# A change to a kernel

A Trainium2 kernel in raw Bass. Each change is traced through the code before it is run; then its result is given, and at the end why.

## The inputs

From the reference program:

~~~python
kernel_name = 'mk_flamingo_gated_d2_seqx_r8_eb0f34'
~~~

The reference program's inputs, by name, type and shape:

~~~text
x: float32 [64, 64, 256]
ctx_1024: float32 [64, 64, 128]
fside_BxSx2_0: float32 [64, 64, 2]
mask_BxS2_bf1: bool [64, 64]
g_xattn: float32 [2]
g_ffn: float32 [2]
L0_xattn_Wq: float32 [256, 256]
L0_xattn_Wkv: float32 [128, 512]
L0_xattn_Wout: float32 [256, 256]
L0_xattn_bout: float32 [256]
L0_ffn_router_weight: float32 [8, 256]
L0_ffn_gate_up_proj: float32 [8, 352, 256]
L0_ffn_down_proj: float32 [8, 256, 176]
L0_ffn_sh_gate_w: float32 [704, 256]
L0_ffn_sh_up_w: float32 [704, 256]
L0_ffn_sh_down_w: float32 [256, 704]
L0_ffn_shared_gate_w: float32 [1, 256]
L1_xattn_Wq: float32 [256, 2048]
L1_xattn_Wk: float32 [128, 1024]
L1_xattn_Wv: float32 [128, 1024]
L1_xattn_Wo: float32 [2048, 256]
L1_ffn_Wg1: float32 [8, 256]
L1_ffn_Wg2: float32 [8, 8]
L1_ffn_Wup: float32 [8, 128, 256]
L1_ffn_bup: float32 [8, 128]
L1_ffn_Wdown: float32 [8, 256, 128]
L1_ffn_bdown: float32 [8, 256]
~~~

## The kernel

This version passes the check below. Parts that the changes do not touch are left out, as marked.

~~~python
import concourse.bass as bass
from concourse import mybir
from contextlib import ExitStack
import numpy as np
F32 = mybir.dt.float32
FR = mybir.dt.float32r
I32 = mybir.dt.int32
U32 = mybir.dt.uint32
U8 = mybir.dt.uint8
ALU = mybir.AluOpType
ACT = mybir.ActivationFunctionType
AX_X = mybir.AxisListType.X
P = 128
ds = bass.ds
B, S, D = 64, 64, 256
CD = 128
T = B * S
NT = T // P
KT = D // P
H0, HD0 = 32, 8
HG = 4
H1, G1 = 16, 8
# ... lines 23 to 33 left out
START = 4
NA = 16
NF = 8
FT = NT // NF
# ... lines 38 to 40 left out
TOP = 2
NJ = TOP * NT + E - 1
# ... lines 43 to 71 left out
    def done(self, ins):
        ins.then_inc(self.sem, 1)
        self.n += 1
        return self.value()
# ... lines 76 to 79 left out
    def wait(self, value=None):
        self.eng.wait_ge(self.sem, self.value() if value is None else value)
def build(nc, a, out):
    with ExitStack() as ctx:
# ... lines 84 to 87 left out
        class Region:
            def __init__(self, at):
                self.at = self.last = at
            def take(self, name, *shape, dtype=F32, over=False):
                n = int(np.prod(shape))
                at = self.last if over else self.at
                t = nc.alloc_sbuf_tensor_at(name, [P, n], dtype, offset=FIRST + 4 * at)
                self.last, self.at = at, max(self.at, at + -(-n // 8) * 8)
                assert self.at <= WORDS, (name, self.at, WORDS)
                v = t[:, :]
                if len(shape) == 1:
                    return v
                names = "abcdef"[:len(shape)]
                return v.rearrange(f"p ({' '.join(names)}) -> p {' '.join(names)}",
                                   **{k: m for k, m in zip(names, shape)})
            def split(self, name, *shape):
                raw = self.take(name + "_raw", *shape)
                lo = self.take(name + "_lo", *shape, dtype=FR, over=True)
                return self.take(name + "_hi", *shape, dtype=FR), lo, raw
            def halves(self, name, *shape):
                return self.take(name + "_hi", *shape, dtype=FR), self.take(name + "_lo", *shape, dtype=FR)
# ... lines 109 to 126 left out
        wts = keep.take("wts", TOP, NT)
# ... lines 128 to 140 left out
        m_hi, m_lo = w1.halves("m", H1, KT, P)
        n_hi, n_lo = w1.halves("n", H1, D)
# ... lines 143 to 146 left out
        mrow = w1.take("mrow", 4 * S, dtype=FR)
        ones_raw = w1.take("ones_raw", P)
        ones = w1.take("ones", P, dtype=FR)
# ... lines 150 to 213 left out
        early = r.at
# ... lines 215 to 228 left out
        f0["own"] = r.take("f0_own", TOP, NT, E)
        assert r.at <= wide + W0N + DOWN0 + SHARED * D
        r = Region(local)
        xg = [r.take(f"xg{n}", D) for n in range(NX)]
        ys = [r.take(f"ys{n}", D) for n in range(NY)]
        r = Region(local + 2 * FT * D)
        xgh, xgl = zip(*(r.halves(f"xg_T{n}", KT, P) for n in range(2)))
        hgh, hgl = zip(*(r.halves(f"hg_T{n}", 2, P) for n in range(2)))
        assert r.at <= local + 2 * FT * D + 2 * KT * FT * P
        r = Region(early)
        q1_raw = r.take("q1_raw", H1, D)
        k1_raw = r.take("k1_raw", G1, CD)
        v1_raw = r.take("v1_raw", G1, CD)
        assert r.at <= f0_end
        r = Region(local + TOP * D)
        o1_raw = r.take("o1_raw", H1, D)
        assert r.at <= early
        r = Region(local)
        xn_b = r.take("xn_b", 2, D)
        yg = xn_b
        xh_b, xl_b = r.halves("xT_b", KT, 2 * P)
        qT = r.take("qT", 4, H1, S)
# ... lines 251 to 257 stand in the diff
        bank = [ctx.enter_context(nc.psum_tensor(f"bank{n}", [P, 512], F32)) for n in range(8)]
        tab = {k: nc.dram_tensor(f"{k}_table", (16, NT * S), F32).ap() for k in ("cos", "sin")}
        biases = nc.dram_tensor("mask_biases", (1, B * S), F32).ap()
        xs_dram = nc.dram_tensor("sorted_x", (ROWS, D), F32).ap()
        ys_dram = nc.dram_tensor("sorted_y", (NJ * P, D), F32).ap()
        names = """x0_loaded x1_loaded x2_loaded x3_loaded const_loaded w0x_loaded w0f_loaded tables_stored tables_loaded
# ... lines 264 to 267 left out
        sel0_loaded sel1_loaded sel1_cast sel_cleared bd_cleared w1_loaded o1_loaded m_psum m_copied n_psum n_copied w0_split w1_split rw_split
        mask_ready biases_stored valid_psum
        b_xn_ready b_xnT_psum b_xh_ready b_xl_ready b_ctx_loaded b_cx_loaded b_q_psum b_q_ready b_cxh b_cxl b_scores b_centred
        b_exp b_recip b_probs b_pT_psum b_pTh b_pTl b_o_psum b_oTh b_oTl b_y_psum b_resid b_mrow
# ... lines 272 to 276 left out
        x_stored0 x_stored1 x_stored2 y_gathered c_added""".split()
# ... lines 278 to 294 left out
        def start(eng, name):
            for n in started[name].split():
                for ph in ("f1",) if n.startswith("f_") else (None,):
                    eng.sem_inc(s[n if ph is None else ph + n[1:]], START)
# ... lines 299 to 302 left out
        def _(sp):
            sp.sem_inc(s["w0f_loaded"], 16)
# ... lines 305 to 323 left out
            for k, dst in (("cos", cosT), ("sin", sinT)):
                for b in range(2):
                    sp.dma_start(dst[64 * b:64 * b + 64, :, :].rearrange("p t c -> p (t c)"),
                                 tab[k][8 * b:8 * b + 8, :].unsqueeze(0).broadcast_to([8, 8, NT * S])).then_inc(
                        s["tables_loaded"], 16)
            sp.wait_ge(s["zeros_ready"], 3)
            with sp.Fori(0, NA) as i:
                sp.wait_ge(s["a_v_psum"], START + i)
                sp.dma_start(ctxT_a.rearrange("p a b -> p (a b)"), a["ctxT"][:, ds(i * 256, 256)]).then_inc(s["a_ctx_loaded"], 16)
                sp.wait_ge(s["w0f_loaded"], i * 16 + 16)
                sp.dma_start(w0_raw[:, ds(i * (W0N // NA), W0N // NA)], a["w0"][:, ds(i * (W0N // NA), W0N // NA)]).then_inc(
                    s["w0f_loaded"], 16)
                sp.dma_start(xs_dram.rearrange("r d -> (r d)")[ds(i * (ROWS * D // NA), ROWS * D // NA)].rearrange(
                    "(p r c) -> p r c", p=P, c=CLEAR), zeros.unsqueeze(1).broadcast_to([P, REPEAT, CLEAR])).then_inc(s["rows_cleared"], 16)
# ... lines 338 to 351 left out
            def load_rows(j):
# ... lines 353 to 355 left out
                sp.dma_start(xg[j % NX], xs_dram[ds(row, P), :]).then_inc(s[f"x{j % NX}_loaded"], 16)
            def store_rows(j):
                sp.wait_ge(s["x_y_ready"], j + 1)
                sp.dma_start(ys_dram[j * P:(j + 1) * P, :], ys[j % NY]).then_inc(s[f"x_stored{j % NY}"], 16)
# ... lines 360 to 369 left out
            for n in range(2):
                sp.wait_ge(s[f"rows_moved{n}"], 16 * TOP * FT * NF // 2)
# ... lines 372 to 383 left out
            sp.dma_start(o1_raw.rearrange("p k n -> p (k n)"), a["wo1"]).then_inc(s["o1_loaded"], 16)
            sp.dma_start(w1_raw, a["w1"]).then_inc(s["o1_loaded"], 16)
            sp.wait_ge(s["n_psum"], H1 // 2)
# ... lines 387 to 389 left out
            with sp.Fori(0, NA) as i:
                sp.wait_ge(s["b_scores"], START + i * 4)
                sp.dma_start(ctxT_b.rearrange("p a b -> p (a b)"), a["ctxT"][:, ds(i * 256, 256)]).then_inc(s["b_ctx_loaded"], 16)
                sp.dma_start(mrow_raw[0:1, :], biases[:, ds(i * 256, 256)]).then_inc(s["b_ctx_loaded"], 16)
                sp.wait_ge(s["b_o_psum"], START + i * 8)
                for half in range(2):
                    sp.dma_start(cx_raw[64 * half:64 * half + 64, :, :],
                                 a["ctx"][ds(i * 4, 4), :, :].rearrange("b k c -> k b c")).then_inc(s["b_cx_loaded"], 16)
# ... lines 398 to 403 left out
            with sp.Fori(0, NF) as i:
                sp.wait_ge(s["f1_resid"], START + i + 1)
                sp.dma_start(os_[:, ds(i * FT, FT), :], x[:, ds(i * FT, FT), :]).then_inc(s["out_stored"], 16)
# ... lines 407 to 410 left out
        def _(pe):
            start(pe, "tensor")
            def split3(dst, lhs, rhs, start, stop):
                (lh, ll), (rh, rl) = lhs, rhs
                pe.matmul(dst, lh, rh, start=start, stop=False, skip_group_check=True)
                pe.matmul(dst, ll, rh, start=False, stop=False, skip_group_check=True)
                return pe.matmul(dst, lh, rl, start=False, stop=stop, skip_group_check=True)
# ... lines 418 to 487 left out
            def late(i, t, lag, step, first):
# ... lines 489 to 519 left out
            def ffn(ph, f, chunks, hidden, gate, up, down, rows_last):
# ... lines 521 to 565 left out
                def spread(i, u, c):
# ... lines 567 to 572 left out
                    pe.matmul(bank[4][0:M, :], f["sel"][:, c, 0:M], f["cT"][u],
                              start=True, stop=True, skip_group_check=True).then_inc(s[f"{ph}_cb_psum"], 1)
# ... lines 575 to 726 left out
            def down_x0(j):
# ... lines 728 to 730 left out
                for h in range(2):
                    m = split3(bank[6 + j % 2][:, 0:D], (hgh[j % 2][0:HALF, h, :], hgl[j % 2][0:HALF, h, :]),
                               tuple(w[h][:, ds(held[j], 1), :].rearrange("p a n -> p (a n)") for w in (dn_hi, dn_lo)), h == 0, h == 1)
# ... lines 734 to 739 left out
            for j in range(NJ + 2):
# ... lines 741 to 744 left out
                expert_at(j + 1)
                if j == 1:
                    pe.wait_ge(s["g_resid"], NF)
                if 1 <= j < NJ + 1:
                    turn_h0(j - 1)
                if j >= 2:
# ... lines 751 to 773 stand in the diff
            pe.wait_ge(s["mask_ready"], 3)
            NB = 4
            def turn_x1(i, first=False):
                pe.wait_ge(s["b_xn_ready"], START + i + 1)
                if not first:
                    pe.wait_ge(s["b_pTh"], START + (i - 1) * NB)
                    pe.wait_ge(s["b_pTl"], START + (i - 1) * NB)
                trb = bank[2][:, :].rearrange("p (k t c) -> p k t c", k=KT, t=2)
                for t in range(2):
                    for k in range(KT):
                        m = pe.transpose(trb[:, k, t, :], xn_b[:, t, k * P:(k + 1) * P], ident)
                m.then_inc(s["b_xnT_psum"], 1)
            def queries1(i, c):
# ... lines 787 to 790 left out
                for u in range(2):
                    for k in range(KT):
                        m = split3(bank[6 + c % 2][:, u * 256:(u + 1) * 256], (m_hi[:, 2 * c + u, k, :], m_lo[:, 2 * c + u, k, :]),
                                   (xh_b[:, k, :], xl_b[:, k, :]), u == 0 and k == 0, k == KT - 1)
                m.then_inc(s["b_q_psum"], 1)
            def scores1(i, b):
                if b == 0:
                    pe.wait_ge(s["b_mrow"], START + i + 1)
# ... lines 799 to 806 stand in the diff
                                  ctxT_b[:, b, :], start=False, stop=(g == G1 - 1), skip_group_check=True)
                m.then_inc(s["b_scores"], 1)
            def turn_probs1(i, b, last):
                pe.wait_ge(s["b_probs"], START + i * NB + b + 1)
                pe.wait_ge(s["b_pTh"], START + i * NB + b)
                pe.wait_ge(s["b_pTl"], START + i * NB + b)
# ... lines 813 to 816 left out
                    m = pe.transpose(bank[2][:, j * P:(j + 1) * P],
                                     probs_b[b].rearrange("p g k -> p (g k)")[:, j * P:(j + 1) * P], ident)
                m.then_inc(s["b_pT_psum"], 1)
            def outputs1(i, b):
                pe.wait_ge(s["b_pTh"], START + i * NB + b + 1)
                pe.wait_ge(s["b_pTl"], START + i * NB + b + 1)
# ... lines 823 to 834 stand in the diff
                    pe.wait_ge(s["b_oTl"], START + i * NB * 2 + 4 * t + 4)
                    pe.wait_ge(s["b_resid"], START + i * 2 + t)
                for h in range(8 * half, 8 * half + 8):
                    j, par, u = h // 4, (h // 2) % 2, h % 2
                    m = split3(bank[3][:, 0:D], (oTh[:, t, j, par, u, :], oTl[:, t, j, par, u, :]),
                               (n_hi[:, h, :], n_lo[:, h, :]), h == 0, h == H1 - 1)
# ... lines 841 to 890 left out
        def _(act):
# ... lines 892 to 905 left out
            def xT_copy(i):
                act.wait_ge(s["a_xnT_psum"], START + i + 1)
                act.wait_ge(s["a_q_psum"], START + i)
                act.activation(xnT_a.rearrange("p k t c -> p (k t c)"), bank[7][:, :], ACT.Copy).then_inc(s["a_xnT_ready"], 1)
            def v_copy(i, t, first=False):
# ... lines 911 to 915 left out
                for par in range(2):
                    rows = slice(64 * par, 64 * par + 64)
                    act.activation(v_bd[rows, t, :, :, par, :].rearrange("p j b d -> p b j d"), vb[rows, t],
                                   ACT.Copy).then_inc(s["a_v_ready"], 1)
            def q_copy(i, t, first=False):
# ... lines 921 to 924 left out
                for b in range(2):
                    rows = slice(64 * b, 64 * b + 64)
                    act.activation(q_bd[rows, :, t, b, :], qs_a[rows, :, t, :], ACT.Copy).then_inc(s["a_q_ready"], 1)
            def pT_copy(i, n):
                act.wait_ge(s["a_pT_psum"], START + i * NS + n + 1)
                act.wait_ge(s["a_o_psum"], START + i * NS + n - 1)
                act.activation(pT_a[n % 2].rearrange("p j c -> p (j c)"), bank[2 + n % 2][:, :], ACT.Copy).then_inc(
                    s["a_pT_ready"], 1)
            def own(i, n):
                act.wait_ge(s["a_o_psum"], START + i * NS + n + 1)
                for b in range(2):
                    c = slice(64 * b, 64 * b + 64)
                    act.activation(oT_a[:, n // 4, n % 4, c], bank[4][:, c], ACT.Copy, scale=ownbatch[:, 64 * b:64 * b + 1]).then_inc(
                        s["a_oT_ready"], 1)
            def attend0(i, first=False, last=False):
                for t in range(NS + 5 if last else NS):
# ... lines 941 to 963 left out
                    if t == 5:
                        act.wait_ge(s["w0f_loaded"], i * 16 + 32)
                        act.activation(w0_hi[:, ds(i * WS, WS)], w0_raw[:, ds(i * WS, WS)], ACT.Copy).then_inc(s["w0_hi"], 1)
# ... lines 967 to 970 left out
            def ffn(ph, f, chunks, hidden, gated):
                last = {c: (hidden - c * P if (c + 1) * P > hidden else P) for c in range(chunks)}
                NL = E + 1 if gated else E
                def xT_high(i, u, k):
                    act.wait_ge(s[f"{ph}_xnT_psum"], START + i * KT + k + 1)
                    act.activation(f["xh"][u][:, k, :], bank[6][:, :], ACT.Copy).then_inc(s[f"{ph}_xh_ready"], 1)
                def logits_copy(i, u):
                    act.wait_ge(s[f"{ph}_logit_psum"], START + i + 1)
                    act.activation(f["lT"][0:NL, :], bank[6][0:NL, :], ACT.Copy if gated else ACT.Tanh).then_inc(
# ... lines 980 to 983 left out
                def weights_high(i, u):
                    act.wait_ge(s[f"{ph}_combT_psum"], START + i + 1)
                    act.activation(f["cT"][u][0:NL, :], bank[6][0:NL, :], ACT.Copy).then_inc(s[f"{ph}_cTh_ready"], 1)
# ... lines 987 to 992 left out
                def high(i, c):
# ... lines 994 to 996 left out
                    act.activation(f["hh"][c % 3][0:M, :], f["act"][c % 3][0:M, :], ACT.Copy).then_inc(
# ... lines 998 to 1024 left out
            def xh_g(i, k):
# ... lines 1026 to 1028 left out
                act.activation(f0["xh"][i % 2][:, k, :], bank[6][:, :], ACT.Copy).then_inc(s["g_xh_ready"], 1)
            def logits_g(i):
                act.wait_ge(s["g_logit_psum"], i + 1)
                act.activation(f0["lT"][0:E + 1, :], bank[6][0:E + 1, :], ACT.Copy).then_inc(s["g_logit_copied"], 1)
# ... lines 1033 to 1041 left out
            def high_g(i, c):
# ... lines 1043 to 1046 left out
                act.activation(f0["hh"][n % 3][0:M, :], f0["s"][n % 3][0:M, :], ACT.Copy).then_inc(s["g_hh_ready"], 1)
            def down_high(h):
                if h == 0:
                    act.wait_ge(s["dn_loaded"], 16 * DOWN_PIECES)
                act.activation(dn_hi[h], dn_raw[h], ACT.Copy).then_inc(s["dn_hi"], 1)
# ... lines 1052 to 1073 left out
            def xh_x0(j):
# ... lines 1075 to 1077 left out
                act.activation(xgh[j % 2].rearrange("p k t -> p (k t)"), bank[j % 2][:, 0:D], ACT.Copy).then_inc(s["x_xh_ready"], 1)
# ... lines 1079 to 1083 left out
            def hh_x0(j):
# ... lines 1085 to 1087 left out
                act.activation(hgh[j % 2][0:HALF].rearrange("p h t -> p (h t)"), bank[4 + j % 2][0:HALF, 0:2 * P], ACT.Copy).then_inc(
                    s["x_hh_ready"], 1)
            def y_x0(j):
# ... lines 1091 to 1093 left out
                act.activation(ys[j % NY], bank[6 + j % 2][:, 0:D], ACT.Copy).then_inc(s["x_y_ready"], 1)
            xh_x0(0)
            for j in range(NJ + 3):
                if j + 1 < NJ:
                    xh_x0(j + 1)
                if j >= 3:
                    y_x0(j - 3)
                if j < NJ:
# ... lines 1102 to 1114 stand in the diff
            def xT_high1(i):
                act.wait_ge(s["b_xnT_psum"], START + i + 1)
                act.wait_ge(s["b_q_psum"], START + i * 8)
                act.activation(xh_b.rearrange("p k t -> p (k t)"), bank[2][:, :], ACT.Copy).then_inc(s["b_xh_ready"], 1)
            def q_copy(i, c):
                act.wait_ge(s["b_q_psum"], START + i * 8 + c + 1)
                act.wait_ge(s["b_scores"], START + i * NB)
                act.activation(qT[:, :, 2 * c:2 * c + 2, :].rearrange("p b h q -> p h b q"),
                               bank[6 + c % 2][:, :].rearrange("p (h b q) -> p h b q", h=2, b=4), ACT.Copy).then_inc(
                    s["b_q_ready"], 1)
            def pth(i, b):
                act.wait_ge(s["b_pT_psum"], START + i * NB + b + 1)
                act.wait_ge(s["b_o_psum"], START + i * NB * 2 + 2 * b)
                act.activation(pTh, bank[2][:, :], ACT.Copy).then_inc(s["b_pTh"], 1)
            def oth(i, b):
                if b % 2 == 0:
                    act.wait_ge(s["b_y_psum"], START + i * 2 + b // 2 - 1)
                for par in range(2):
                    act.wait_ge(s["b_o_psum"], START + i * NB * 2 + 2 * b + par + 1)
                    act.activation(oTh[:, b // 2, :, par, :, (b % 2) * S:(b % 2 + 1) * S],
                                   bank[4 + par][:, :].rearrange("p (j u q) -> p j u q", j=4, u=2), ACT.Copy).then_inc(
                        s["b_oTh"], 1)
            def attend1(i, first=False, last=False):
                def expo(b):
                    act.wait_ge(s["b_centred"], START + i * NB + b + 1)
# ... lines 1140 to 1149 left out
                act.wait_ge(s["b_o_psum"], START + i * 8)
                act.activation(cx_hi, cx_raw, ACT.Copy).then_inc(s["b_cxh"], 1)
# ... lines 1152 to 1175 left out
        def _(pool):
# ... lines 1177 to 1183 left out
            def heads(i, n):
# ... lines 1185 to 1187 left out
                pool.tensor_tensor(k_hd[n % NK], k_rot[:, n % 4, n // 4, :].unsqueeze(1).broadcast_to([P, E, S]),
                                   headmask.unsqueeze(2).broadcast_to([P, E, S]), ALU.mult).then_inc(s["a_khd_ready"], 1)
            def bias(i):
                pool.wait_ge(s["a_xn_ready"], START + i + 1)
                pool.tensor_tensor(x[:, ds(i * 2, 2), :], x[:, ds(i * 2, 2), :],
                                   gbout.unsqueeze(1).broadcast_to([P, 2, D]), ALU.add).then_inc(s["a_bias"], 1)
            def sine(i, swapped, wanted, done):
                pool.wait_ge(s[wanted], START + i + 1)
                pool.sem_inc(s["passed"], 1)
                w = swapped.rearrange("p g t k -> p g (t k)")
                pool.tensor_tensor(w, w, angles(sinT, i), ALU.mult).then_inc(s[done], 1)
            def attend0(i, first=False, last=False):
                for n in range(NS):
# ... lines 1201 to 1213 left out
                    if n == 6:
                        pool.wait_ge(s["w0_hi"], START + i + 1)
                        pool.tensor_tensor(w0_lo[:, ds(i * WS, WS)], w0_raw[:, ds(i * WS, WS)],
                                           w0_hi[:, ds(i * WS, WS)], ALU.subtract).then_inc(s["w0_split"], 1)
# ... lines 1218 to 1225 left out
            pool.sem_inc(s["a_loop_done"], 1)
            pool.wait_ge(s["a_loop_done"], 3)
            pool.wait_ge(s["rows_cleared"], 16 * NA)
            def scatter(i):
                pool.wait_ge(s["g_slots_ready"], i + 1)
                for t in range(FT):
                    for c in range(TOP):
                        at = f0["slots"][:, c, i * FT + t:i * FT + t + 1]
                        pool.indirect_dma_start(out=xs_dram, out_offset=bass.IndirectOffsetOnAxis(ap=at, axis=0),
                                                in_=f0["xn"][i % 2][:, t, :], in_offset=None).then_inc(s[f"rows_moved{i % 2}"], 16)
            for i in range(NF):
                scatter(i)
                if i in (4, 5):
                    h = i - 4
                    pool.wait_ge(s["dn_hi"], h + 1)
                    pool.tensor_tensor(dn_lo[h], dn_raw[h], dn_hi[h], ALU.subtract).then_inc(s["dn_lo"], 1)
            def gather(tile):
                if tile == 0:
                    pool.wait_ge(s["g_table_ready"], 2)
# ... lines 1245 to 1255 stand in the diff
            for tile in range(4):
                gather(tile)
            for i in range(NA):
                for b in range(NB):
                    pool.wait_ge(s["b_recip"], START + i * NB + b + 1)
                    pool.tensor_tensor(probs_b[b], probs_b[b], rs_b[:, b, :].unsqueeze(2).broadcast_to([P, G1, S]),
# ... lines 1262 to 1270 left out
        def _(ve):
# ... lines 1272 to 1298 left out
            def moments(tile, count):
# ... lines 1300 to 1303 left out
                ve.sem_inc(s["passed"], 1)
# ... lines 1305 to 1308 left out
            def stats(n):
                ve.tensor_scalar(sd, mv[:, :, 1], LN_EPS, None, ALU.add).then_inc(s["sd_wanted"], 1)
# ... lines 1311 to 1315 left out
            def normalise(dst, tile):
                return ve.tensor_scalar(dst, x[:, ds(tile, 1), :], rstd[:, ds(tile, 1)], nmr[:, ds(tile, 1)], ALU.mult, ALU.add)
            stats(0)
            NS = 8
            def norm0(i):
# ... lines 1321 to 1324 left out
                ve.sem_inc(s["a_xn_ready"], 1)
            def rope(i, psum, here, swapped, read, wanted):
                ve.wait_ge(s[psum], START + i + 1)
                ve.sem_inc(s["passed"], 1)
# ... lines 1329 to 1334 left out
            def queries_in(i):
                ve.wait_ge(s["a_q_read"], START + i + 1)
                ve.wait_ge(s["a_q_turned"], START + i + 1)
                ve.tensor_tensor(qs_a, qs_a, qw_a, ALU.add).then_inc(s["a_q_sum"], 1)
# ... lines 1339 to 1341 left out
            def keys_in(i):
# ... lines 1343 to 1345 left out
                ve.tensor_tensor(k_rot, ks_a, kw_a, ALU.add).then_inc(s["a_k_ready"], 1)
# ... lines 1347 to 1353 left out
            def centre0(i, n, maximum):
                ve.wait_ge(s["a_pT_psum"], START + i * NS + n - NP + 1)
                st.wait(maximum)
                ve.tensor_tensor(probs_a[n % NP], bank[n % 2][:, :].rearrange("p (h k) -> p h k", h=E),
                                 rm_a[:, n % 2, :].unsqueeze(2).broadcast_to([P, E, S]), ALU.subtract).then_inc(s["a_centred"], 1)
# ... lines 1359 to 1361 left out
            def resid0(i, n):
                if n % 4 == 3:
# ... lines 1364 to 1366 left out
                    xt = x[:, ds(i * 2 + u, 1), :].rearrange("p a d -> p (a d)")
                    ve.scalar_tensor_tensor(out=xt, in0=bank[5][:, 0:D], scalar=gates[:, 0:1], in1=xt,
                                            op0=ALU.mult, op1=ALU.add).then_inc(s["a_resid"], 1)
            def moments0(i, n):
                if n % 4 == 3:
                    ve.wait_ge(s["a_resid"], START + i * 2 + n // 4 + 1)
                    ve.sem_inc(s["passed"], 1)
                    st.done(ve.bn_stats(bn[:, 0, :], x[:, ds(i * 2 + n // 4, 1), :].rearrange("p a d -> p (a d)")))
            def gathered0(i, n):
                if n % 4 == 3:
                    st.wait()
                    ve.sem_inc(s["passed"], 1)
# ... lines 1379 to 1383 left out
            def late(i, t, lag, step, first):
# ... lines 1385 to 1423 left out
            ve.sem_inc(s["a_loop_done"], 1)
# ... lines 1425 to 1439 left out
            def ffn(ph, f, chunks, hidden, gated, gate, out_stats):
# ... lines 1441 to 1518 left out
                def block_(i, u, more):
# ... lines 1520 to 1541 left out
                    for y in range(2):
                        xt = x[:, ds(i * FT + 2 * y, 2), :].rearrange("p a d -> p (a d)")
# ... lines 1544 to 1584 left out
            def norm_g(i):
# ... lines 1586 to 1591 left out
                ve.sem_inc(s["g_xn_ready"], 1)
            def xl_g(i, k):
                ve.wait_ge(s["g_xh_ready"], i * KT + k + 1)
                ve.tensor_tensor(f0["xl"][i % 2][:, k, :], bank[6][:, :], f0["xh"][i % 2][:, k, :], ALU.subtract).then_inc(
                    s["g_xl_ready"], 1)
            def largest_g(i):
# ... lines 1598 to 1610 left out
                ve.sem_inc(s["g_delta_ready"], 1)
            def counts_g(i):
# ... lines 1613 to 1627 left out
                ve.sem_inc(s["g_counted"], 1)
# ... lines 1629 to 1635 left out
            def slots_g(i):
# ... lines 1637 to 1641 left out
                    st.done(ve.tensor_tensor(f0["at"][:, c], f0["own"][:, c, tiles_of(i), :], f0["pos"], ALU.mult))
# ... lines 1643 to 1647 left out
                ve.sem_inc(s["g_slots_ready"], 1)
# ... lines 1649 to 1665 left out
            def table_g():
# ... lines 1667 to 1678 left out
                ve.sem_inc(s["g_table_ready"], 1)
            def places_g():
# ... lines 1681 to 1690 left out
                ve.sem_inc(s["g_table_ready"], 1)
# ... lines 1692 to 1696 left out
            def low_g(i, c):
                n, M = i * NS0 + c, width[c]
                ve.wait_ge(s["g_hh_ready"], n + 1)
                ve.tensor_tensor(f0["hl"][n % 3][0:M, :], f0["s"][n % 3][0:M, :], f0["hh"][n % 3][0:M, :], ALU.subtract).then_inc(
# ... lines 1701 to 1747 left out
            def xl_x0(j):
                ve.wait_ge(s["x_xh_ready"], j + 1)
                ve.tensor_tensor(xgl[j % 2].rearrange("p k t -> p (k t)"), bank[j % 2][:, 0:D],
                                 xgh[j % 2].rearrange("p k t -> p (k t)"), ALU.subtract).then_inc(s["x_xl_ready"], 1)
# ... lines 1752 to 1755 left out
            def hl_x0(j):
                ve.wait_ge(s["x_hh_ready"], j + 1)
                ve.tensor_tensor(hgl[j % 2][0:HALF].rearrange("p h t -> p (h t)"), bank[4 + j % 2][0:HALF, 0:2 * P],
                                 hgh[j % 2][0:HALF].rearrange("p h t -> p (h t)"), ALU.subtract).then_inc(s["x_hl_ready"], 1)
            xl_x0(0)
            for j in range(NJ + 1):
                if j + 1 < NJ:
                    xl_x0(j + 1)
                if j < NJ:
# ... lines 1765 to 1779 stand in the diff
                var, r = mv_new[:, 2:4, 1], rstd[:, ds(i * 2, 2)]
                for t in range(2):
                    st.done(ve.bn_stats(bn[:, 4 + t, :], x[:, ds(i * 2 + t, 1), :].rearrange("p a d -> p (a d)")))
                st.wait()
                ve.sem_inc(s["passed"], 1)
                for t in range(2):
                    st.done(ve.bn_aggr(mv_new[:, 2 + t, :], bn[:, 4 + t, :]))
                st.wait()
                v, guess, part = sd[:, 0:2], sd[:, 2:4], sd[:, 4:6]
                st.done(ve.tensor_scalar(v, var, LN_EPS, None, ALU.add))
                st.wait()
                st.done(ve.tensor_scalar(guess.bitcast(I32), v.bitcast(I32), 1, None, ALU.logical_shift_right))
                st.wait()
                st.done(ve.tensor_scalar(guess.bitcast(I32), guess.bitcast(I32), -1.0, float(0x5F3759DF), ALU.mult, ALU.add))
                st.wait()
                for step in range(3):
                    st.done(ve.tensor_tensor(part, guess, guess, ALU.mult))
                    st.wait()
                    st.done(ve.tensor_tensor(part, part, v, ALU.mult))
                    st.wait()
                    st.done(ve.tensor_scalar(part, part, -0.5, 1.5, ALU.mult, ALU.add))
                    st.wait()
                    st.done(ve.tensor_tensor(r if step == 2 else guess, guess, part, ALU.mult))
                    st.wait()
                st.done(ve.scalar_tensor_tensor(out=nmr[:, ds(i * 2, 2)], in0=mv_new[:, 2:4, 0], scalar=-1.0, in1=r, op0=ALU.mult, op1=ALU.mult))
                st.wait()
            ve.wait_ge(s["w0x_loaded"], 80)
            st.done(ve.tensor_copy(maskrow[0:B, :], maskraw.bitcast(U8)[0:B, :]))
            st.wait()
            st.done(ve.tensor_reduce(validb[0:B, 0:1], maskrow[0:B, :], AX_X, ALU.max))
            st.wait()
            st.done(ve.tensor_copy(valid[0:B, :], validb[0:B, 0:1].broadcast_to([B, P])))
# ... lines 1812 to 1827 stand in the diff
            st.wait()
# ... lines 1829 to 1843 stand in the diff
                                 xh_b.rearrange("p k t -> p (k t)"), ALU.subtract).then_inc(s["b_xl_ready"], 1)
            def resid1(i, t):
                ve.wait_ge(s["b_y_psum"], START + i * 2 + t + 1)
                xt = x[:, ds(i * 2 + t, 1), :].rearrange("p a d -> p (a d)")
                ve.scalar_tensor_tensor(out=xt, in0=bank[3][:, 0:D], scalar=gates[:, 2:3], in1=xt,
                                        op0=ALU.mult, op1=ALU.add).then_inc(s["b_resid"], 1)
            def moments1(i):
                ve.wait_ge(s["b_resid"], START + i * 2 + 2)
                ve.sem_inc(s["passed"], 1)
                moments(i * 2, 2)
            def mask_row(i):
                ve.wait_ge(s["b_ctx_loaded"], i * 32 + 32)
                ve.wait_ge(s["b_scores"], START + i * NB)
                ve.tensor_copy(mrow[0:1, :], mrow_raw[0:1, :]).then_inc(s["b_mrow"], 1)
            def ptl(i, b):
                ve.wait_ge(s["b_pTh"], START + i * NB + b + 1)
                ve.tensor_tensor(pTl, bank[2][:, :], pTh, ALU.subtract).then_inc(s["b_pTl"], 1)
            def otl(i, b):
                for par in range(2):
                    ve.wait_ge(s["b_oTh"], START + i * NB * 2 + 2 * b + par + 1)
                    cols = slice((b % 2) * S, (b % 2 + 1) * S)
                    ve.tensor_tensor(oTl[:, b // 2, :, par, :, cols],
                                     bank[4 + par][:, :].rearrange("p (j u q) -> p j u q", j=4, u=2),
                                     oTh[:, b // 2, :, par, :, cols], ALU.subtract).then_inc(s["b_oTl"], 1)
            def attend1(i, first=False, last=False, more=True):
                def centre(b):
                    ve.wait_ge(s["b_scores"], START + i * NB + b + 1)
                    sc = bank[b % 2][:, :].rearrange("p (g k) -> p g k", g=G1)
                    st.done(ve.tensor_reduce(rm_b[:, b % 2, :], sc, AX_X, ALU.max))
                    ve.wait_ge(s["b_pT_psum"], START + i * NB)
                    st.wait()
                    ve.tensor_tensor(probs_b[b], sc, rm_b[:, b % 2, :].unsqueeze(2).broadcast_to([P, G1, S]),
                                     ALU.subtract).then_inc(s["b_centred"], 1)
                def weigh(b):
                    ve.wait_ge(s["b_exp"], START + i * NB + b + 1)
                    st.done(ve.tensor_reduce(rs_b[:, b, :], probs_b[b], AX_X, ALU.add))
                    st.wait()
                    st.done(ve.reciprocal(rs_b[:, b, :], rs_b[:, b, :]))
                    st.wait()
                    ve.tensor_scalar(rs_b[:, b, :], rs_b[:, b, :], validb[:, ds(i * NB + b, 1)], None,
                                     ALU.mult).then_inc(s["b_recip"], 1)
                centre(0)
                if not first:
# ... lines 1887 to 1894 stand in the diff
                centre(2)
                weigh(1)
                if not last:
                    xT_low1(i + 1)
                centre(3)
                ve.wait_ge(s["b_cxh"], START + i + 1)
                ve.tensor_tensor(cx_lo, cx_raw, cx_hi, ALU.subtract).then_inc(s["b_cxl"], 1)
                ptl(i, 0)
# ... lines 1903 to 1908 stand in the diff
                    moments1(i - 1)
                otl(i, 1)
                ptl(i, 2)
# ... lines 1912 to 1924 stand in the diff
            ve.tensor_tensor(w1_lo, w1_raw, w1_hi, ALU.subtract).then_inc(s["w1_split"], 1)
            attend1(0, first=True)
            with ve.Fori(1, NA - 2) as i:
                st.loop(i, STEPS["b"], 1)
                attend1(i)
            st.end(NA - 2)
            attend1(NA - 2, more=False)
            attend1(NA - 1, more=False, last=True)
# ... lines 1933 to 2016 left out
~~~

## The check

Each version is built for the chip and then run in the instruction-level simulator with its race detector on. The run must end, and the outputs must be finite and agree with the reference within bounds. A version can fail by a data race, a semaphore race, a deadlock, NaN or inf, wrong values, a read of memory that it has not written, or a refusal by the build. The simulator fills memory that was never written with NaN and refuses most reads of bytes that still belong to an earlier tile. The race detector takes semaphore waits and drains, with what follows from them, as order. Queue order serves between TensorE's matmuls and transposes, except in the row-tile case below; on another engine it does not order a compute instruction's write after an earlier compute instruction's read, whatever the distance. It also counts as data races, when nothing orders them, two engines on one PSUM bank and 32-partition quadrant, reads included; two matmuls from different row tiles of one tiling mode into one bank and quadrant; and two Pool instructions in which different Q7 cores both read or both write the same 16 partitions, the cores being counted from each operand's start partition. A wait on an engine's compute instruction covers its earlier compute instructions. Most reads of SBUF or PSUM bytes last written under another tensor's name are refused, padding included.

## Change 1, to the kernel above

~~~diff
--- before.py
+++ after.py
@@ -251,7 +251,10 @@
         cx_hi, cx_lo, cx_raw = r.split("cx", 4, CD)
         probs_b = [r.take(f"probs_b{n}", G1, S) for n in range(4)]
         pTh, pTl = r.halves("pT_b", 4 * P)
+        late = Region(r.at)
         oTh, oTl = r.halves("oT_b", 2, 4, 2, 2, P)
+        yg1 = late.take("yg1", TOP, D)
+        assert late.at <= early
         rm_b = w1.take("rm_b", 2, G1)
         rs_b = w1.take("rs_b", 4, G1)
         assert w1.at <= w0.at
@@ -751,23 +754,24 @@
                     down_x0(j - 2)
             pe.wait_ge(s["w1_loaded"], 16 * (H1 + 8))
             pe.wait_ge(s["x_y_ready"], NJ)
-            for h in range(H1):
-                if h >= 2:
-                    pe.wait_ge(s["m_copied"], h - 1)
-                for k in range(KT):
-                    m = pe.matmul(bank[h % 2][:, k * P:(k + 1) * P], q1_raw[:, h, k * P:(k + 1) * P], k1_raw[:, h // 2, :],
-                                  start=True, stop=True)
+            for c in range(H1 // 2):
+                if c >= 4:
+                    pe.wait_ge(s["m_copied"], c - 3)
+                for u in range(2):
+                    for k in range(KT):
+                        m = pe.matmul(bank[c % 4][:, (2 * u + k) * P:(2 * u + k + 1) * P], q1_raw[:, 2 * c + u, k * P:(k + 1) * P],
+                                      k1_raw[:, c, :], start=True, stop=True)
                 m.then_inc(s["m_psum"], 1)
             pe.wait_ge(s["o1_loaded"], 32)
             for c in range(H1 // 2):
-                if c >= 2:
-                    pe.wait_ge(s["n_copied"], c - 1)
+                if c >= 4:
+                    pe.wait_ge(s["n_copied"], c - 3)
                 for u in range(2):
-                    m = pe.matmul(bank[2 + c % 2][:, u * D:(u + 1) * D], v1_raw[:, c, :], o1_raw[:, 2 * c + u, :],
+                    m = pe.matmul(bank[4 + c % 4][:, u * D:(u + 1) * D], v1_raw[:, c, :], o1_raw[:, 2 * c + u, :],
                                   start=True, stop=True)
                 m.then_inc(s["n_psum"], 1)
             pe.wait_ge(s["mask_ready"], 1)
-            pe.wait_ge(s["m_copied"], H1)
+            pe.wait_ge(s["m_copied"], H1 // 2)
             pe.matmul(bank[0][:, 0:B], valid[0:B, :], ident[0:B, 0:B], start=True, stop=True).then_inc(s["valid_psum"], 1)
             pe.wait_ge(s["mask_ready"], 2)
             pe.wait_ge(s["n_copied"], H1 // 2)
@@ -799,8 +803,8 @@
                     pe.wait_ge(s["b_q_ready"], START + i * 8 + 8)
                     pe.wait_ge(s["b_ctx_loaded"], i * 32 + 32)
                 pe.wait_ge(s["b_centred"], START + i * NB + b - 1)
-                pe.matmul(bank[b % 2][:, :].rearrange("p (g k) -> p g k", g=G1), ones[0:1, :],
-                          mrow[0:1, b * S:(b + 1) * S].unsqueeze(1).broadcast_to([1, G1, S]),
+                pe.matmul(bank[b % 2][:, :].rearrange("p (g k) -> p g k", g=G1), ones,
+                          mrow[:, b * S:(b + 1) * S].unsqueeze(1).broadcast_to([P, G1, S]),
                           start=True, stop=False, skip_group_check=True)
                 for g in range(G1):
                     m = pe.matmul(bank[b % 2][:, g * S:(g + 1) * S], qT[:, b, 2 * g:2 * g + 2, :].rearrange("p h q -> p (h q)"),
@@ -823,12 +827,14 @@
                 if b == 0:
                     pe.wait_ge(s["b_cxh"], START + i + 1)
                     pe.wait_ge(s["b_cxl"], START + i + 1)
-                for par in range(2):
-                    pe.wait_ge(s["b_oTh"], START + i * NB * 2 + 2 * b - 1 + par)
-                    pe.wait_ge(s["b_oTl"], START + i * NB * 2 + 2 * b - 1 + par)
-                    rows = slice(64 * par, 64 * par + 64)
-                    split3(bank[4 + par][:, :], (cx_hi[rows, b, :], cx_lo[rows, b, :]), (pTh[rows, :], pTl[rows, :]),
-                           True, True).then_inc(s["b_o_psum"], 1)
+                pe.wait_ge(s["b_oTh"], START + i * NB * 2 + 2 * b)
+                pe.wait_ge(s["b_oTl"], START + i * NB * 2 + 2 * b)
+                for n, (c, p) in enumerate(((cx_hi, pTh), (cx_lo, pTh), (cx_hi, pTl))):
+                    for par in range(2):
+                        rows = slice(64 * par, 64 * par + 64)
+                        m = pe.matmul(bank[4 + par][:, :], c[rows, b, :], p[rows, :], start=(n == 0), stop=(n == 2), skip_group_check=True)
+                        if n == 2:
+                            m.then_inc(s["b_o_psum"], 1)
             def project1(i, t, half):
                 if half == 0:
                     pe.wait_ge(s["b_oTh"], START + i * NB * 2 + 4 * t + 4)
@@ -1102,13 +1108,13 @@
                     silu_x0(j)
                 if 1 <= j < NJ + 1:
                     hh_x0(j - 1)
-            for h in range(H1):
-                act.wait_ge(s["m_psum"], h + 1)
-                act.activation(m_hi[:, h].rearrange("p k c -> p (k c)"), bank[h % 2][:, 0:256], ACT.Copy).then_inc(
+            for c in range(H1 // 2):
+                act.wait_ge(s["m_psum"], c + 1)
+                act.activation(m_hi[:, 2 * c:2 * c + 2].rearrange("p u k c -> p (u k c)"), bank[c % 4][:, :], ACT.Copy).then_inc(
                     s["scalar_steps"], 1)
             for c in range(H1 // 2):
                 act.wait_ge(s["n_psum"], c + 1)
-                act.activation(n_hi[:, 2 * c:2 * c + 2, :].rearrange("p u n -> p (u n)"), bank[2 + c % 2][:, :],
+                act.activation(n_hi[:, 2 * c:2 * c + 2, :].rearrange("p u n -> p (u n)"), bank[4 + c % 4][:, :],
                                ACT.Copy).then_inc(s["scalar_steps"], 1)
             NB = 4
             SCALE1 = float(CD) ** -0.5
@@ -1245,11 +1251,13 @@
                     for n in range(NY):
                         pool.wait_ge(s[f"x_stored{n}"], 16 * len(range(n, NJ, NY)))
                 else:
-                    pool.wait_ge(s["c_added"], tile)
+                    if tile != 1:
+                        pool.wait_ge(s["c_added"], tile)
                     if tile % 2 == 0:
                         pool.wait_ge(s["b_xnT_psum"], START + tile // 2)
+                rows = yg1 if tile == 1 else yg
                 for c in range(TOP):
-                    pool.indirect_dma_start(out=yg[:, c, :], out_offset=None, in_=ys_dram,
+                    pool.indirect_dma_start(out=rows[:, c, :], out_offset=None, in_=ys_dram,
                                             in_offset=bass.IndirectOffsetOnAxis(ap=place_of[:, c, tile:tile + 1], axis=0)).then_inc(
                         s["y_gathered"], 16)
             NB = 4
@@ -1765,15 +1773,21 @@
                     product_x0(j)
                 if j >= 1:
                     hl_x0(j - 1)
-            def add_tile(tile):
+            def add_tile(tile, rows=yg):
                 ve.wait_ge(s["y_gathered"], tile * 32 + 32)
                 xt = x[:, ds(tile, 1), :].rearrange("p a d -> p (a d)")
                 for c in range(TOP):
-                    m = ve.scalar_tensor_tensor(out=xt, in0=yg[:, c, :], scalar=wts[:, c, ds(tile, 1)], in1=xt, op0=ALU.mult, op1=ALU.add)
+                    m = ve.scalar_tensor_tensor(out=xt, in0=rows[:, c, :], scalar=wts[:, c, ds(tile, 1)], in1=xt, op0=ALU.mult, op1=ALU.add)
                     if c == 0:
                         st.done(m)
                         st.wait()
                 m.then_inc(s["c_added"], 1)
+            def norm1(i):
+                ve.wait_ge(s["b_xnT_psum"], START + i)
+                st.done(normalise(xn_b[:, 0:1, :], i * 2))
+                st.done(normalise(xn_b[:, 1:2, :], i * 2 + 1))
+                st.wait()
+                ve.sem_inc(s["b_xn_ready"], 1)
             def stats_b(i):
                 ve.wait_ge(s["c_added"], i * 2 + 2)
                 ve.sem_inc(s["passed"], 1)
@@ -1812,16 +1826,17 @@
             st.done(ve.tensor_scalar(maskrow[0:B, :], maskrow[0:B, :], 1.0, -MASKED, ALU.subtract, ALU.mult))
             st.wait()
             ve.sem_inc(s["mask_ready"], 1)
-            for h in range(H1):
-                ve.wait_ge(s["scalar_steps"], h + 1)
-                ve.tensor_tensor(m_lo[:, h].rearrange("p k c -> p (k c)"), bank[h % 2][:, 0:256],
-                                 m_hi[:, h].rearrange("p k c -> p (k c)"), ALU.subtract).then_inc(s["m_copied"], 1)
+            for c in range(H1 // 2):
+                ve.wait_ge(s["scalar_steps"], c + 1)
+                ve.tensor_tensor(m_lo[:, 2 * c:2 * c + 2].rearrange("p u k c -> p (u k c)"), bank[c % 4][:, :],
+                                 m_hi[:, 2 * c:2 * c + 2].rearrange("p u k c -> p (u k c)"), ALU.subtract).then_inc(s["m_copied"], 1)
             add_tile(0)
-            add_tile(1)
+            add_tile(1, yg1)
             stats_b(0)
+            norm1(0)
             for c in range(H1 // 2):
-                ve.wait_ge(s["scalar_steps"], H1 + c + 1)
-                ve.tensor_tensor(n_lo[:, 2 * c:2 * c + 2, :].rearrange("p u n -> p (u n)"), bank[2 + c % 2][:, :],
+                ve.wait_ge(s["scalar_steps"], H1 // 2 + c + 1)
+                ve.tensor_tensor(n_lo[:, 2 * c:2 * c + 2, :].rearrange("p u n -> p (u n)"), bank[4 + c % 4][:, :],
                                  n_hi[:, 2 * c:2 * c + 2, :].rearrange("p u n -> p (u n)"), ALU.subtract).then_inc(s["n_copied"], 1)
             ve.wait_ge(s["valid_psum"], 1)
             st.done(ve.tensor_copy(validb, bank[0][:, 0:B]))
@@ -1829,15 +1844,10 @@
             ve.sem_inc(s["mask_ready"], 1)
             ve.wait_ge(s["n_psum"], H1 // 2)
             st.done(ve.memset(ones_raw, 1.0))
+            st.done(ve.memset(mrow.bitcast(F32), 0.0))
             st.wait()
             ve.tensor_copy(ones, ones_raw).then_inc(s["mask_ready"], 1)
             NB = 4
-            def norm1(i):
-                ve.wait_ge(s["b_xnT_psum"], START + i)
-                st.done(normalise(xn_b[:, 0:1, :], i * 2))
-                st.done(normalise(xn_b[:, 1:2, :], i * 2 + 1))
-                st.wait()
-                ve.sem_inc(s["b_xn_ready"], 1)
             def xT_low1(i):
                 ve.wait_ge(s["b_xh_ready"], START + i + 1)
                 ve.tensor_tensor(xl_b.rearrange("p k t -> p (k t)"), bank[2][:, :],
@@ -1887,8 +1897,6 @@
                     otl(i - 1, 3)
                     resid1(i - 1, 0)
                 if not last:
-                    add_tile(i * 2 + 3)
-                    stats_b(i + 1)
                     norm1(i + 1)
                 centre(1)
                 weigh(0)
@@ -1903,6 +1911,8 @@
                 weigh(2)
                 weigh(3)
                 otl(i, 0)
+                if more:
+                    add_tile(i * 2 + 4)
                 ptl(i, 1)
                 if not first:
                     resid1(i - 1, 1)
@@ -1912,13 +1922,15 @@
                 if not last:
                     mask_row(i + 1)
                 otl(i, 2)
+                ptl(i, 3)
                 if more:
-                    add_tile(i * 2 + 4)
-                ptl(i, 3)
-            norm1(0)
+                    add_tile(i * 2 + 5)
+                    stats_b(i + 2)
             xT_low1(0)
             mask_row(0)
             add_tile(2)
+            add_tile(3)
+            stats_b(1)
             ve.wait_ge(s["o1_loaded"], 32)
             st.done(ve.tensor_copy(w1_hi, w1_raw))
             st.wait()
~~~

### Trace

1. The diff, hunk by hunk.
- Hunk 1: new buffer `yg1` [P, 2, 256] fp32, at the address where `oTh` begins.
- Hunk 2 (PE): `m` products two heads per bank in `bank[c % 4]`, 8 trips; `n` products move to `bank[4 + c % 4]`; waits on `m_copied`, `n_copied` rescaled.
- Hunk 3 (PE): the mask matmul reads `ones` and `mrow` on all 128 partitions.
- Hunk 4 (PE): `outputs1` interleaves two row tiles into banks 4 and 5; one wait pair on `b_oTh`, `b_oTl`.
- Hunk 5 (ACT): `m_hi`, `n_hi` copies follow the new banks; `scalar_steps` totals 16.
- Hunk 6 (Pool): `gather(1)` writes `yg1` and drops its `c_added` wait.
- Hunks 7, 8 (DVE): `add_tile` takes `rows`; `norm1(0)` moves up; `m_lo`, `n_lo` follow the banks.
- Hunk 9: `memset` of `mrow` as F32.
- Hunks 10 to 12: `add_tile` and `stats_b` move one iteration earlier.

2. `y_gathered` and the first two gathers. Before the change `gather(1)` began with `pool.wait_ge(s["c_added"], tile)`. `c_added` reaches 1 only after `add_tile(0)`, which follows `ve.wait_ge(s["y_gathered"], 32)`. That kept tile 1's two DMAs out of flight until the wait at 32 had passed.
Now `if tile != 1` skips it, and `tile % 2 == 0` is false, so `gather(1)` has no wait at all. Pool issues four indirect DMAs back to back, two into `yg` and two into `yg1`, each with `.then_inc(s["y_gathered"], 16)`.
`add_tile(0)` waits for `0 * 32 + 32 = 32` out of a total of 64 in flight. Can increments of tile 1 help to reach 32? The Trainium skill, DMA: Bandwidth & Descriptors, states that each of the 16 engines posts its own +1, and that with two DMAs in flight on one semaphore the later one's early completions can fill the count before the earlier has landed. So 32 can be made of, for instance, 16 + 8 from tile 0 and 8 from tile 1.
Does another wait order tile 1's increments after that DVE wait? The next Pool wait is in `gather(2)`, after all four DMAs are issued. Nothing stands between. The wait at 32 can be met by different increments, and the read of `yg[:, c, :]` rests on it.

3. Later gathers. `gather(2)` waits `c_added >= 2`, so both adds are done, and `b_xnT_psum >= START + 1 = 5`, so `turn_x1(0)` has read `xn_b`, which is `yg`. `add_tile(1, yg1)` waits for 64, the full total then in flight. `add_tile(2)` waits 96, `gather(3)` waits `c_added >= 3`, `add_tile(3)` waits 128. These are one pair at a time.
In `attend1(0)`: `norm1(1)` writes `xn_b` after `add_tile(3)` has read it. `c_added >= 4` is waited in `stats_b(1)`, which orders that write. `gather(4)` waits `b_xnT_psum >= 6`, the transpose of block 1, before overwriting. With `NA = 16`, `more` holds for i = 0 to 13, so the last adds are tiles 30 and 31 and the last statistics `stats_b(15)`; `NT = 32` agrees. The lines that place gathers 4 to 31 in the Pool loop are left out.

4. `yg1` over `oTh`. `oTh` holds 2·4·2·2·128 = 4096 words; `yg1` takes the first 512. `yg1` is written by the gathers before `add_tile(1, yg1)` reads it under that name. `oth(0, 0)` waits `b_o_psum`, which follows `turn_x1(0)` on PE, which waits `b_xn_ready` from `norm1(0)`, which follows `stats_b(0)` and its `c_added >= 2`. That chain puts the first `oTh` write after the last `yg1` read.
`o1_raw` starts at `local + 512` and spans 4096 words, to `local + 4608`. `xn_b` (512), `xh_b`, `xl_b` (1024) and `qT` (4096) already reach `local + 5632`, so `yg1` lies beyond it. `assert late.at <= early` cannot be summed, since `early` depends on lines left out.

5. `m` loop, banks 0 to 3. Trip c = 0 writes columns 0 to 511 of bank 0 in four single matmuls on disjoint columns, each with `start=True, stop=True`; none accumulates. Head `2c + u` uses `k1_raw[:, c, :]`, equal to the old `h // 2`. Trip 4 reuses bank 0 after `m_copied >= 1`; trip 7 reuses bank 3 after `m_copied >= 4`. DVE reads `bank[c % 4]` after `scalar_steps >= c + 1`, so ACT and DVE alternate. First use follows `x_y_ready >= NJ`; what orders DVE's last expert reads of banks 2 and 3 lies partly in lines left out.

6. `n` loop, banks 4 to 7. Trip 4 waits `n_copied >= 1` for bank 4; trip 7 waits 4 for bank 7. DVE waits `scalar_steps >= 8 + c + 1`, from 9 to 16, matching eight `m` and eight `n` increments by ACT. Banks 6 and 7 were last read by `y_x0`, covered by `x_y_ready >= NJ`. The `valid` matmul into bank 0 waits `m_copied >= 8`, the new total.

7. `norm1(0)` moved up. It waits `b_xnT_psum >= START`, met by the start value, and writes `xn_b`, `local` to `local + 512`, below `o1_raw`. `add_tile(0)`'s read is covered by `c_added >= 2`. Is there a cycle? `add_tile(0)` needs gathers that wait on `g_table_ready` and on stores; the `n` trips 4 to 7 need `n_copied`, which DVE issues after `norm1(0)`; `gather(2)` needs `turn_x1(0)`, which needs `mask_ready >= 3`, given by DVE before `add_tile(2)`. No cycle forms.

8. `mrow`. The memset covers all 128 partitions of the same tensor, followed by `st.wait()`, then `mask_ready` reaches 3. `mask_row` writes row 0 only, so the sum over 128 rows of ones times `mrow` equals row 0. The memset writes F32 into a tensor that a float32r matmul reads; the passing code routes `ones` through `ones_raw` and a copy. Whether the build accepts the F32 writer, the Trainium skill does not say. This stays open.

9. `outputs1`. Row tile 0 writes only bank 4, row tile 64 only bank 5, so no two row tiles share a bank there. For i = 0, b = 0 the waits are 4, met at start. For b = 1 they are 6: both `oth(0, 0)` and both `otl(0, 0)` increments, so both banks are free. DVE issues `otl(i, 0)` before `ptl(i, 1)`, and `otl(i - 1, 3)` before `ptl(i, 0)`, so the stricter wait can be met. `b_o_psum` still rises twice per call, bank 4 first.

10. Weighing. One fault follows from printed lines: the wait on `y_gathered` at 32 with four DMAs in flight on that semaphore (step 2). It is structural and present on every schedule. The resulting unordered read of `yg` comes after that wait, so it ranks second. A build refusal over the F32 memset of `mrow` or the new assert would come earlier, but the first rests on what the skill does not say and the second on unseen lines. The forecast is a semaphore race on `y_gathered` at `add_tile(0)`.

Verdict before the run: it fails with a semaphore race (chance of passing: 7 in 100).

### Result

The version failed with a semaphore race.

~~~text
SemaphoreRace: DVE (I-15511) waits for semaphore $233 y_gathered >= 32, which can be met by Pool (I-13256) (incremented it to 16), Pool (I-13259) (incremented it to 32) and also by Pool (I-13262) (incremented it to 48), Pool (I-13265) (incremented it to 64): on hardware the wait may pass after either.
~~~

## Why change 1 failed

Another version passed the same check. Against the failing version:

~~~diff
--- before.py
+++ after.py
@@ -1773,8 +1773,8 @@
                     product_x0(j)
                 if j >= 1:
                     hl_x0(j - 1)
-            def add_tile(tile, rows=yg):
-                ve.wait_ge(s["y_gathered"], tile * 32 + 32)
+            def add_tile(tile, rows=yg, more=0):
+                ve.wait_ge(s["y_gathered"], (tile + more) * 32 + 32)
                 xt = x[:, ds(tile, 1), :].rearrange("p a d -> p (a d)")
                 for c in range(TOP):
                     m = ve.scalar_tensor_tensor(out=xt, in0=rows[:, c, :], scalar=wts[:, c, ds(tile, 1)], in1=xt, op0=ALU.mult, op1=ALU.add)
@@ -1830,7 +1830,7 @@
                 ve.wait_ge(s["scalar_steps"], c + 1)
                 ve.tensor_tensor(m_lo[:, 2 * c:2 * c + 2].rearrange("p u k c -> p (u k c)"), bank[c % 4][:, :],
                                  m_hi[:, 2 * c:2 * c + 2].rearrange("p u k c -> p (u k c)"), ALU.subtract).then_inc(s["m_copied"], 1)
-            add_tile(0)
+            add_tile(0, more=1)
             add_tile(1, yg1)
             stats_b(0)
             norm1(0)
~~~

The fault is the dropped wait in `gather`. With `if tile != 1` around `pool.wait_ge(s["c_added"], tile)`, and `tile % 2 == 0` false, `gather(1)` waits on nothing. Pool issues four indirect DMAs, each `.then_inc(s["y_gathered"], 16)`. The message lists them: I-13256 (16) and I-13259 (32), likely tile 0's, then I-13262 (48) and I-13265 (64), likely tile 1's. DVE's I-15511 is `add_tile(0)`, waiting for `0 * 32 + 32 = 32`, a value that tile 1's increments can help to reach.

The rule is in the message and in the Trainium skill, DMA: Bandwidth & Descriptors: each of 16 engines posts its own +1, so with several DMAs in flight on one semaphore a partial count does not show which has landed. In the original kernel `c_added >= 1` held tile 1's DMAs back until `add_tile(0)` had finished.

The repair adds `more`, and `add_tile(0, more=1)` waits for `(0 + 1) * 32 + 32 = 64`, all four DMAs. `gather(2)` waits `c_added >= 2`, so no fifth DMA can contribute. That is a cure, and it also orders the read of `yg`.

A chip would be exposed too: that page reports stale data on trn2 from this pattern, here `yg` read early and added into `x` (not run).

The trace in hindsight. Step 2 decided it: `gather(1)` left without a wait, four DMAs totalling 64 on `y_gathered`, and `add_tile(0)` waiting at 32. One line of step 1 is too wide: hunks 10 to 12 move `stats_b` and the odd tile's `add_tile` one iteration earlier, but `add_tile(i * 2 + 4)` stays in iteration i and only moves up within it. The message is a race, not a build refusal, so the build accepted the F32 `memset` of `mrow` (step 8) and `assert late.at <= early` (step 4); that settles nothing about the chip. The second fault, the unordered read of `yg`, is gone in the passing version, whose wait at 64 covers it. Steps 3 (placing of gathers 4 to 31), 4 (`early`) and 5 (DVE's last expert reads of banks 2 and 3) rested partly on left-out lines; the passing version leaves that code unchanged.

To carry over. When a change removes the wait in front of a DMA so that it overlaps earlier DMAs on the same semaphore, recount every wait on that semaphore. Each must count every increment that is ordered neither after the wait nor after the increments it counts, or each in-flight buffer needs its own semaphore.
